# A change to a kernel

A Trainium2 kernel in raw Bass. Each change is traced through the code before it is run; then its result is given, and at the end why.

## The kernel

This version passes the check below.

~~~python
from contextlib import ExitStack
import concourse.bass as bass
from concourse import mybir
F32 = mybir.dt.float32
F32R = mybir.dt.float32r
I32 = mybir.dt.int32
ALU = mybir.AluOpType
ACT = mybir.ActivationFunctionType
AX = mybir.AxisListType.X
D = 128
S = 128
HD = 8
HEADS = 16
GRP = 4
UNIT = 8
SEQ = 2
T = SEQ * S
HID_T = 3
VW = HD + 1
PW = 2 * VW
NQK = 3
EPS = 1e-5
W_SCALE = 1.0 / 127.0
SCORE_SCALE = float(HD) ** -0.5
DMA = 16
K, Q = 0, 1
SLOTS = {K: ((0, 2), (1,)), Q: ((0, 1), (2,))}
MAX_ROWS = slice(3, 128, 16)
def build(nc, x, ctx_T, w_qk, w_vo, columns, bo, w_gu, w_dn, out):
    NB = x.shape[0]
    BT = NB * SEQ
    NU = BT * 2
    with ExitStack() as stack:
        def sb(name, shape, dt=F32):
            return stack.enter_context(nc.sbuf_tensor(name, shape, dt))
        totals = {}
        def sem(name, total):
            s = stack.enter_context(nc.semaphore(name))
            totals[s] = total
            return s
        def wait(eng, s, count):
            count = min(count, totals[s])
            if count > 0:
                eng.wait_ge(s, count)
        def has(m):
            return 0 <= m < NB
        gu_int = sb("gu_int", [D, 2, HID_T, D], I32)
        dn_int = sb("dn_int", [D, HID_T, D], I32)
        wqkT = sb("wqkT", [D, 2, D])
        wvoT = sb("wvoT", [D, 2, D])
        guT = sb("guT", [D, 2, HID_T, D])
        dnT = sb("dnT", [D, HID_T, D])
        ident = sb("ident", [D, D])
        cols = sb("cols", [D, 5])
        bv_wide = sb("bv_wide", [D, D])
        bo_all = sb("bo_all", [D, D])
        tanh_g = sb("tanh_g", [D, 2])
        out_bias = sb("out_bias", [D, D])
        ones_rows = sb("ones_rows", [32, GRP * T], F32R)
        zero_rows = sb("zero_rows", [32, GRP * T], F32R)
        x_all = sb("x_all", [S, NB, SEQ, D])
        c_all = sb("c_all", [D, NB, T])
        stats = sb("stats", [S, 2, 6])
        var_eps = sb("var_eps", [S, 2, SEQ])
        neg_half = sb("neg_half", [S, SEQ])
        rstd = sb("rstd", [S, 2, SEQ])
        xn = sb("xn", [S, SEQ, D])
        xnT = sb("xnT", [D, 2, T])
        qk_hi = sb("qk_hi", [D, 2, 2, T], F32R)
        qk_lo = sb("qk_lo", [D, 2, 2, T], F32R)
        rows = {K: sb("k_rows", [D, NQK, GRP, T], F32R), Q: sb("q_rows", [D, NQK, GRP, T], F32R)}
        v_ones = sb("v_ones", [S, 2, SEQ, HEADS, PW])
        neg_max = sb("neg_max", [S, SEQ, D])
        neg_max_T = sb("neg_max_T", [HEADS, SEQ, 2, S], F32R)
        probs = sb("probs", [S, 2, UNIT, S])
        o_raw = sb("o_raw", [D, T])
        o_inv = sb("o_inv", [S, HEADS])
        o_tok = sb("o_tok", [S, D])
        oT = sb("oT", [D, S])
        xn2 = sb("xn2", [S, SEQ, D])
        xn2T = sb("xn2T", [D, T])
        th = sb("th", [D, HID_T, T])
        up = sb("up", [D, HID_T, T])
        gated = sb("gated", [D, HID_T, T])
        hT = sb("hT", [D, HID_T, T])
        def banks(name, n=1):
            return stack.enter_context(nc.psum_tensor(name, [128, n * 512], F32))
        ps_m = banks("ps_m", 2)
        ps_s = banks("ps_s", 2)
        ps_o = banks("ps_o")
        ps_t = banks("ps_t")
        ps_a = banks("ps_a")
        ps_b = banks("ps_b")
        ffn_bank = [ps_b, ps_a, ps_b]
        x_loaded = [sem(f"x_loaded{m}", DMA) for m in range(NB)]
        c_loaded = [sem(f"c_loaded{m}", DMA) for m in range(NB)]
        w_qk_in = sem("w_qk_in", DMA)
        cols_in = sem("cols_in", DMA)
        w_vo_in = sem("w_vo_in", DMA)
        bo_in = sem("bo_in", DMA)
        w_ffn_in = sem("w_ffn_in", 2 * DMA)
        ones_landed = sem("ones_landed", NQK * DMA)
        zero_landed = sem("zero_landed", NB * DMA)
        spread = {K: sem("k_spread", 3 * NB * DMA), Q: sem("q_spread", 3 * NB * DMA)}
        max_landed = [sem(f"max_landed{b}", NB * 2 * DMA) for b in range(SEQ)]
        stored = sem("stored", NB * DMA)
        ident_set = sem("ident_set", 3)
        rows_set = sem("rows_set", 2)
        neg_max_set = sem("neg_max_set", 1)
        v_cleared = sem("v_cleared", 1)
        v_ones_set = sem("v_ones_set", 2)
        o_cleared = sem("o_cleared", 1)
        tanh_ready = sem("tanh_ready", 1)
        wo_ready = sem("wo_ready", 1)
        bv_set = sem("bv_set", 1)
        bias_summed = sem("bias_summed", 1)
        bias_ready = sem("bias_ready", 1)
        gu_w_ready = sem("gu_w_ready", 1)
        dn_w_ready = sem("dn_w_ready", 1)
        max_scored = sem("max_scored", NU)
        scored = sem("scored", NU)
        av_done = sem("av_done", NU)
        max_turned = sem("max_turned", BT)
        o_turned = sem("o_turned", BT)
        otok_turned = sem("otok_turned", BT)
        proj_done = sem("proj_done", BT)
        xn_turned = sem("xn_turned", NB)
        kq_done = sem("kq_done", 2 * NB)
        v_done = sem("v_done", NB)
        xn2_turned = sem("xn2_turned", NB)
        gu_done = sem("gu_done", NB * HID_T)
        down_done = sem("down_done", NB)
        exp_done = sem("exp_done", NU)
        nm_hi_ready = sem("nm_hi_ready", BT)
        o_raw_ready = sem("o_raw_ready", BT)
        oT_ready = sem("oT_ready", BT)
        v_ready = sem("v_ready", NB)
        xnT_ready = sem("xnT_ready", NB)
        hi_ready = sem("hi_ready", 2 * NB)
        xn2T_ready = sem("xn2T_ready", NB)
        up_ready = sem("up_ready", NB * HID_T)
        th_ready = sem("th_ready", NB * HID_T)
        max_done = sem("max_done", NU)
        nm_lo_ready = sem("nm_lo_ready", BT)
        lo_ready = sem("lo_ready", 2 * NB)
        stats_done = [sem("stats1_done", NB), sem("stats2_done", NB)]
        o_inv_done = sem("o_inv_done", BT)
        o_tok_ready = sem("o_tok_ready", BT)
        x1_ready = sem("x1_ready", BT)
        x2_ready = sem("x2_ready", NB)
        gated_done = sem("gated_done", NB * HID_T)
        var_ready = [sem("var1_ready", NB), sem("var2_ready", NB)]
        rstd_done = [sem("rstd1_done", NB), sem("rstd2_done", NB)]
        centred = [sem("centred1", NB), sem("centred2", NB)]
        xn_ready = sem("xn_ready", NB)
        xn2_ready = sem("xn2_ready", NB)
        res_ready = sem("res_ready", NB)
        h_ready = sem("h_ready", NB * HID_T)
        FIRST, LAST = -3, NB + 2
        block = stack.enter_context(nc.Block())
        @block.sync
        def _(sp):
            def load(m):
                if has(m):
                    sp.dma_start(x_all[:, m], x[m]).then_inc(x_loaded[m], DMA)
                    sp.dma_start(c_all[:, m], ctx_T[m]).then_inc(c_loaded[m], DMA)
            def store(m):
                if has(m):
                    wait(sp, x2_ready, m + 1)
                    sp.dma_start(out[m], x_all[:, m]).then_inc(stored, DMA)
            def place_maxima(m, b):
                if has(m):
                    wait(sp, nm_hi_ready, 2 * m + b + 1)
                    wait(sp, nm_lo_ready, 2 * m + b + 1)
                    for part in range(2):
                        at = 3 + 16 * part
                        sp.dma_start(rows[Q][at:128:32, m % NQK, :, b * S:(b + 1) * S].bitcast(F32),
                                     neg_max_T[:, b, part, :].bitcast(F32)).then_inc(max_landed[b], DMA)
            def spread_rows(m, w, part):
                if has(m):
                    wait(sp, (hi_ready, lo_ready)[part], 2 * m + w + 1)
                    src = (qk_hi, qk_lo)[part]
                    for slot in SLOTS[w][part]:
                        sp.dma_start(rows[w][slot:128:4, m % NQK].bitcast(F32),
                                     src[:, m % 2, w, :].bitcast(F32)).then_inc(spread[w], DMA)
            def clear_max_rows(m):
                if has(m) and m >= NQK:
                    wait(sp, scored, 4 * (m - NQK + 1))
                    sp.dma_start(rows[Q][MAX_ROWS, m % NQK].bitcast(F32),
                                 zero_rows[0:UNIT, :].bitcast(F32)).then_inc(zero_landed, DMA)
            def step(n):
                place_maxima(n, 1)
                spread_rows(n + 2, K, 0)
                spread_rows(n + 2, Q, 0)
                spread_rows(n + 2, K, 1)
                spread_rows(n + 2, Q, 1)
                clear_max_rows(n + 2)
                load(n + 5)
                store(n - 3)
                place_maxima(n + 1, 0)
            sp.dma_start(x_all[:, 0], x[0]).then_inc(x_loaded[0], DMA)
            sp.dma_start(wqkT[:, :, :], w_qk).then_inc(w_qk_in, DMA)
            sp.dma_start(cols[:, :], columns).then_inc(cols_in, DMA)
            sp.dma_start(c_all[:, 0], ctx_T[0]).then_inc(c_loaded[0], DMA)
            load(1)
            sp.wait_ge(rows_set, 2)
            for j in range(NQK):
                sp.dma_start(rows[K][3:128:4, j].bitcast(F32), ones_rows[:, :].bitcast(F32)
                             ).then_inc(ones_landed, DMA)
                sp.dma_start(rows[Q][3:128:4, j].bitcast(F32), zero_rows[:, :].bitcast(F32)
                             ).then_inc(zero_landed, DMA)
            sp.dma_start(wvoT[:, :, :], w_vo).then_inc(w_vo_in, DMA)
            sp.dma_start(bo_all[:, :], bo.partition_broadcast(D)).then_inc(bo_in, DMA)
            sp.dma_start(gu_int[:, :, :, :], w_gu).then_inc(w_ffn_in, DMA)
            sp.dma_start(dn_int[:, :, :], w_dn).then_inc(w_ffn_in, DMA)
            for n in range(FIRST, LAST + 1):
                step(n)
            sp.wait_ge(stored, NB * DMA)
        @block.gpsimd
        def _(pool):
            def normalise(which, m, dst, ready):
                st = stats[:, which, :].rearrange("p (b k) -> p b k", k=3)
                wait(pool, stats_done[which], m + 1)
                pool.tensor_scalar(var_eps[:, which, :], st[:, :, 2], 1.0 / D, EPS, ALU.mult, ALU.add
                                   ).then_inc(var_ready[which], 1)
                pool.tensor_tensor(dst[:, :, :], x_all[:, m], st[:, :, 1].unsqueeze(2).to_broadcast([S, SEQ, D]),
                                   ALU.subtract).then_inc(centred[which], 1)
                wait(pool, var_ready[which], m + 1)
                pool.tensor_tensor(rstd[:, which, :], var_eps[:, which, :], neg_half[:, :], ALU.pow
                                   ).then_inc(rstd_done[which], 1)
                wait(pool, rstd_done[which], m + 1)
                wait(pool, centred[which], m + 1)
                pool.tensor_tensor(dst[:, :, :], dst[:, :, :],
                                   rstd[:, which, :].unsqueeze(2).to_broadcast([S, SEQ, D]),
                                   ALU.mult).then_inc(ready, 1)
            def normalise_inputs(m):
                if has(m):
                    wait(pool, xn_turned, m)
                    normalise(0, m, xn, xn_ready)
            def normalise_x1(m):
                if has(m):
                    wait(pool, xn2_turned, m)
                    normalise(1, m, xn2, xn2_ready)
            def add_bias(m):
                if has(m):
                    wait(pool, bias_ready, 1)
                    pool.tensor_tensor(x_all[:, m], x_all[:, m],
                                       out_bias[:, :].unsqueeze(1).to_broadcast([S, SEQ, D]),
                                       ALU.add).then_inc(res_ready, 1)
            def hidden(m, third):
                if has(m):
                    wait(pool, gated_done, HID_T * m + third + 1)
                    wait(pool, up_ready, HID_T * m + third + 1)
                    wait(pool, down_done, m)
                    pool.tensor_tensor(hT[:, third, :], gated[:, third, :], up[:, third, :],
                                       ALU.mult).then_inc(h_ready, 1)
            def step(n):
                normalise_x1(n - 2)
                normalise_inputs(n + 3)
                add_bias(n)
                hidden(n - 2, 0)
                hidden(n - 2, 1)
                hidden(n - 2, 2)
            pool.memset(ident[:, :], 0.0).then_inc(ident_set, 1)
            pool.wait_ge(ident_set, 1)
            pool.affine_select(out=ident[:, :], in_=ident[:, :], compare_op=ALU.not_equal, fill=1.0, base=0,
                               pattern=[[-1, D]], channel_multiplier=1).then_inc(ident_set, 1)
            pool.memset(neg_half[:, :], -0.5).then_inc(ident_set, 1)
            pool.wait_ge(ident_set, 3)
            for n in range(FIRST, LAST + 1):
                step(n)
        @block.vector
        def _(dve):
            def row_stats(which, m):
                if has(m):
                    if which == 0:
                        wait(dve, x_loaded[m], DMA)
                    else:
                        wait(dve, x1_ready, SEQ * (m + 1))
                    wait(dve, (xn_ready, xn2_ready)[which], m)
                    dve.bn_stats(stats[:, which, :], x_all[:, m].rearrange("p b d -> p d b")
                                 ).then_inc(stats_done[which], 1)
            def row_maxima(m, t):
                if has(m):
                    u, b, e = 4 * m + t, t // 2, 1 - t % 2
                    wait(dve, max_scored, u + 1)
                    wait(dve, max_turned, 2 * (m - 1) + b + 1)
                    dve.tensor_reduce(neg_max[:, b, e * UNIT:(e + 1) * UNIT],
                                      ps_m[:, :].rearrange("p (h k) -> p h k", h=UNIT),
                                      AX, ALU.max, negate=True).then_inc(max_done, 1)
            def maxima_low(m, b):
                if has(m):
                    wait(dve, nm_hi_ready, 2 * m + b + 1)
                    dve.tensor_tensor(neg_max_T[:, b, 1, :], ps_t[0:HEADS, 0:S],
                                      neg_max_T[:, b, 0, :].bitcast(F32), ALU.subtract
                                      ).then_inc(nm_lo_ready, 1)
            def low_part(m, w):
                if has(m):
                    wait(dve, hi_ready, 2 * m + 2)
                    dve.scalar_tensor_tensor(out=qk_lo[:, m % 2, w, :], in0=ps_b[:, T * w:T * (w + 1)],
                                             scalar=cols[:, w:w + 1], in1=qk_hi[:, m % 2, w, :].bitcast(F32),
                                             op0=ALU.add, op1=ALU.subtract).then_inc(lo_ready, 1)
            def first_residual(m, b):
                if has(m):
                    wait(dve, proj_done, 2 * m + b + 1)
                    wait(dve, res_ready, m + 1)
                    dve.tensor_tensor(x_all[:, m, b, :], ps_t[:, 0:D], x_all[:, m, b, :],
                                      ALU.add).then_inc(x1_ready, 1)
            def second_residual(m):
                if has(m):
                    wait(dve, down_done, m + 1)
                    dve.tensor_tensor(x_all[:, m], ps_a[:, 0:T].rearrange("p (s d) -> p s d", s=SEQ),
                                      x_all[:, m], ALU.add).then_inc(x2_ready, 1)
            def normalise(m, b):
                if has(m):
                    s = 2 * m + b
                    o_v = ps_t[:, 0:T].rearrange("p (h w) -> p h w", w=32)
                    both = [ps_t[:, :].ap[0], [32, UNIT], [VW, 2]]
                    den = bass.AP(ps_t[:, :].tensor, HD, both)
                    num = bass.AP(ps_t[:, :].tensor, 0, [*both, [1, HD]])
                    wait(dve, o_turned, s + 1)
                    dve.reciprocal(o_inv[:, :].rearrange("p (h i) -> p h i", i=2), den).then_inc(o_inv_done, 1)
                    wait(dve, o_inv_done, s + 1)
                    wait(dve, otok_turned, s)
                    dve.tensor_tensor(o_tok[:, :].rearrange("p (h i d) -> p h i d", i=2, d=HD), num,
                                      o_inv[:, :].rearrange("p (h i) -> p h i", i=2).unsqueeze(3).to_broadcast(
                                          [S, UNIT, 2, HD]), ALU.mult).then_inc(o_tok_ready, 1)
            def gate(m, third):
                if has(m):
                    c = HID_T * m + third
                    wait(dve, th_ready, c + 1)
                    wait(dve, h_ready, c - 2)
                    dve.scalar_tensor_tensor(out=gated[:, third, :], in0=th[:, third, :], scalar=1.0,
                                             in1=ffn_bank[third][:, 0:T], op0=ALU.add,
                                             op1=ALU.mult).then_inc(gated_done, 1)
            def step(n):
                row_maxima(n + 1, 0)
                maxima_low(n, 1)
                row_stats(0, n + 3)
                low_part(n + 2, K)
                low_part(n + 2, Q)
                second_residual(n - 3)
                row_maxima(n + 1, 1)
                first_residual(n - 1, 0)
                normalise(n - 1, 1)
                row_maxima(n + 1, 2)
                maxima_low(n + 1, 0)
                gate(n - 2, 0)
                row_maxima(n + 1, 3)
                first_residual(n - 1, 1)
                row_stats(1, n - 1)
                gate(n - 2, 1)
                normalise(n, 0)
                gate(n - 2, 2)
            dve.memset(ones_rows[:, :].bitcast(F32), 1.0).then_inc(rows_set, 1)
            dve.memset(zero_rows[:, :].bitcast(F32), 0.0).then_inc(rows_set, 1)
            step(-3)
            dve.memset(neg_max[:, :, :], 0.0).then_inc(neg_max_set, 1)
            dve.memset(v_ones[:, :, :, :, :], 0.0).then_inc(v_cleared, 1)
            dve.memset(ps_o[:, :], 0.0).then_inc(o_cleared, 1)
            dve.wait_ge(v_cleared, 1)
            for i in range(2):
                dve.memset(v_ones[:, :, :, i:HEADS:2, i * VW + HD], 1.0).then_inc(v_ones_set, 1)
            dve.wait_ge(cols_in, DMA)
            step(-2)
            dve.tensor_copy(bv_wide[:, :], cols[:, 2:3].to_broadcast([D, D])).then_inc(bv_set, 1)
            dve.wait_ge(w_vo_in, DMA)
            dve.wait_ge(tanh_ready, 1)
            dve.tensor_scalar(wvoT[:, 1, :], wvoT[:, 1, :], tanh_g[:, 0:1], None, ALU.mult).then_inc(wo_ready, 1)
            dve.wait_ge(bias_summed, 1)
            dve.wait_ge(bo_in, DMA)
            dve.scalar_tensor_tensor(out=out_bias[:, :], in0=bo_all[:, :], scalar=tanh_g[:, 0:1], in1=ps_s[:, 0:D],
                                     op0=ALU.mult, op1=ALU.add).then_inc(bias_ready, 1)
            dve.wait_ge(neg_max_set, 1)
            step(-1)
            dve.wait_ge(w_ffn_in, 2 * DMA)
            dve.tensor_scalar(dnT[:, :, :], dn_int[:, :, :], tanh_g[:, 1:2], 0.5 * W_SCALE, ALU.mult, ALU.mult
                              ).then_inc(dn_w_ready, 1)
            for n in range(FIRST + 3, LAST + 1):
                step(n)
        @block.scalar
        def _(act):
            def exponentials(n, t):
                if has(n):
                    u = 4 * n + t
                    wait(act, scored, u + 1)
                    wait(act, av_done, u - 1)
                    act.activation(probs[:, u % 2, :, :], ps_s[:, :].rearrange("p (h q) -> p h q", h=UNIT),
                                   ACT.Exp, scale=SCORE_SCALE).then_inc(exp_done, 1)
            def maxima_high(m, b):
                if has(m):
                    wait(act, max_turned, 2 * m + b + 1)
                    act.copy(neg_max_T[:, b, 0, :], ps_t[0:HEADS, 0:S]).then_inc(nm_hi_ready, 1)
            def high_part(m, w):
                if has(m):
                    wait(act, kq_done, 2 * m + 2)
                    act.activation(qk_hi[:, m % 2, w, :], ps_b[:, T * w:T * (w + 1)], ACT.Identity,
                                   bias=cols[:, w:w + 1]).then_inc(hi_ready, 1)
            def copy_values(m, b):
                if has(m):
                    s = 2 * m + b
                    wait(act, av_done, 2 * (s + 1))
                    wait(act, o_turned, s)
                    act.copy(o_raw[:, :], ps_o[:, 0:T]).then_inc(o_raw_ready, 1)
            def copy_output(m, b):
                if has(m):
                    s = 2 * m + b
                    wait(act, otok_turned, s + 1)
                    wait(act, proj_done, s)
                    act.copy(oT[:, :], ps_t[:, 0:S]).then_inc(oT_ready, 1)
            def copy_v(m):
                if has(m):
                    wait(act, v_done, m + 1)
                    wait(act, av_done, 4 * (m - 1))
                    dst = v_ones[:, m % 2]
                    act.copy(bass.AP(dst.tensor, dst.offset, [dst.ap[0], [2 * PW, SEQ * HEADS // 2], [PW + VW, 2],
                                                              [1, HD]]),
                             ps_t[:, 0:T].rearrange("p (h i d) -> p h i d", i=2, d=HD)).then_inc(v_ready, 1)
            def copy_inputs(m):
                if has(m):
                    wait(act, xn_turned, m + 1)
                    act.copy(xnT[:, m % 2], ps_a[:, 0:T]).then_inc(xnT_ready, 1)
            def copy_xn2(m):
                if has(m):
                    wait(act, xn2_turned, m + 1)
                    act.copy(xn2T[:, :], ps_a[:, 0:T]).then_inc(xn2T_ready, 1)
            def up_and_tanh(m, third):
                if has(m):
                    c = HID_T * m + third
                    wait(act, gu_done, c + 1)
                    wait(act, h_ready, c - 2)
                    act.copy(up[:, third, :], ffn_bank[third][:, T:2 * T]).then_inc(up_ready, 1)
                    act.activation(th[:, third, :], ffn_bank[third][:, 0:T], ACT.Tanh, scale=0.5).then_inc(th_ready, 1)
            def step(n):
                exponentials(n, 0)
                maxima_high(n, 1)
                high_part(n + 2, K)
                high_part(n + 2, Q)
                copy_values(n - 1, 1)
                copy_output(n - 1, 0)
                exponentials(n, 1)
                copy_xn2(n - 2)
                exponentials(n, 2)
                up_and_tanh(n - 2, 0)
                maxima_high(n + 1, 0)
                copy_values(n, 0)
                copy_output(n - 1, 1)
                exponentials(n, 3)
                up_and_tanh(n - 2, 1)
                copy_v(n + 1)
                up_and_tanh(n - 2, 2)
                copy_inputs(n + 3)
            act.wait_ge(cols_in, DMA)
            act.activation(tanh_g[:, :], cols[:, 3:5], ACT.Tanh).then_inc(tanh_ready, 1)
            step(-3)
            step(-2)
            act.wait_ge(v_ones_set, 2)
            step(-1)
            act.wait_ge(w_ffn_in, 2 * DMA)
            act.activation(guT[:, :, :, :], gu_int[:, :, :, :], ACT.Copy, scale=W_SCALE
                           ).then_inc(gu_w_ready, 1)
            for n in range(FIRST + 3, LAST + 1):
                step(n)
        @block.tensor
        def _(pe):
            def maxima_score(m, t, g):
                b, e = t // 2, 1 - t % 2
                for rr in range(2):
                    r = 32 * (2 * e + rr)
                    mm = pe.matmul(ps_m[:, 512 * rr + S * g:512 * rr + S * (g + 1)],
                                   rows[Q][r:r + 32, m % NQK, g, b * S:(b + 1) * S],
                                   rows[K][r:r + 32, m % NQK, g, b * S:(b + 1) * S], start=True, stop=True)
                if g == GRP - 1:
                    mm.then_inc(max_scored, 1)
            def score(m, t, g):
                b, e = t // 2, t % 2
                for rr in range(2):
                    r = 32 * (2 * e + rr)
                    mm = pe.matmul(ps_s[:, 512 * rr + S * g:512 * rr + S * (g + 1)],
                                   rows[K][r:r + 32, m % NQK, g, b * S:(b + 1) * S],
                                   rows[Q][r:r + 32, m % NQK, g, b * S:(b + 1) * S], start=True, stop=True)
                if g == GRP - 1:
                    mm.then_inc(scored, 1)
            def scores(n, t):
                if has(n + 1):
                    if t == 0:
                        for w in (K, Q):
                            wait(pe, spread[w], 3 * DMA * (n + 2))
                        wait(pe, zero_landed, DMA * (n + 2))
                    wait(pe, max_done, 4 * (n + 1) + t)
                if has(n):
                    if t % 2 == 0:
                        wait(pe, max_landed[t // 2], 2 * DMA * (n + 1))
                    wait(pe, exp_done, 4 * n + t)
                for g in range(GRP):
                    if has(n + 1):
                        maxima_score(n + 1, t, g)
                    if has(n):
                        score(n, t, g)
            def values(n, t):
                if has(n):
                    b, e, u = t // 2, t % 2, 4 * n + t
                    wait(pe, exp_done, u + 1)
                    if t == 0:
                        wait(pe, v_ready, n + 1)
                    if e == 0:
                        wait(pe, o_raw_ready, 2 * n + b)
                    for i in range(2):
                        for c in range(GRP):
                            h = 2 * c + i
                            mm = pe.matmul(ps_o[32 * c:32 * c + PW, S * e:S * (e + 1)],
                                           v_ones[:, n % 2, b, UNIT * e + h, :], probs[:, u % 2, h, :],
                                           start=(i == 0), stop=(i == 1))
                    mm.then_inc(av_done, 1)
            def turn_maxima(m, b):
                if has(m):
                    s = 2 * m + b
                    wait(pe, max_done, 2 * (s + 1))
                    wait(pe, o_tok_ready, s - 2)
                    wait(pe, nm_lo_ready, s)
                    if b == 1:
                        wait(pe, v_ready, m + 1)
                    pe.transpose(ps_t[:, 0:S], neg_max[:, b, :], ident[:, :]).then_inc(max_turned, 1)
            def turn_output(m, b):
                if has(m):
                    s = 2 * m + b
                    wait(pe, o_tok_ready, s + 1)
                    wait(pe, nm_lo_ready, s + 4)
                    pe.transpose(ps_t[:, 0:S], o_tok[:, :], ident[:, :]).then_inc(otok_turned, 1)
            def project_output(m, b):
                if has(m):
                    s = 2 * m + b
                    wait(pe, oT_ready, s + 1)
                    pe.matmul(ps_t[:, 0:D], oT[:, :], wvoT[:, 1, :], start=True, stop=True).then_inc(proj_done, 1)
            def turn_values(m, b):
                if has(m):
                    s = 2 * m + b
                    wait(pe, o_raw_ready, s + 1)
                    wait(pe, x1_ready, s)
                    if b == 0:
                        wait(pe, v_ready, m + 2)
                    for e in range(2):
                        mm = pe.transpose(ps_t[:, S * e:S * (e + 1)], o_raw[:, S * e:S * (e + 1)], ident[:, :])
                    mm.then_inc(o_turned, 1)
            def project_v(m):
                if has(m):
                    wait(pe, c_loaded[m], DMA)
                    wait(pe, nm_lo_ready, SEQ * m + 1)
                    wait(pe, x1_ready, SEQ * (m - 1))
                    for s in range(SEQ):
                        mm = pe.matmul(ps_t[:, D * s:D * (s + 1)], c_all[:, m, S * s:S * (s + 1)], wvoT[:, 0, :],
                                       start=True, stop=True)
                    mm.then_inc(v_done, 1)
            def turn_inputs(m):
                if has(m):
                    wait(pe, xn_ready, m + 1)
                    wait(pe, gated_done, HID_T * (m - 5) + 2)
                    for s in range(SEQ):
                        mm = pe.transpose(ps_a[:, S * s:S * (s + 1)], xn[:, s, :], ident[:, :])
                    mm.then_inc(xn_turned, 1)
            def project_kq(m):
                if has(m):
                    wait(pe, c_loaded[m], DMA)
                    wait(pe, gated_done, HID_T * (m - 4))
                    pe.matmul(ps_b[:, 0:T], wqkT[:, K, :], c_all[:, m], start=True, stop=True).then_inc(kq_done, 1)
                    wait(pe, xnT_ready, m + 1)
                    pe.matmul(ps_b[:, T:2 * T], wqkT[:, Q, :], xnT[:, m % 2], start=True, stop=True
                              ).then_inc(kq_done, 1)
            def turn_xn2(m):
                if has(m):
                    wait(pe, xn2_ready, m + 1)
                    wait(pe, x2_ready, m)
                    wait(pe, xnT_ready, m + 5)
                    for s in range(SEQ):
                        mm = pe.transpose(ps_a[:, S * s:S * (s + 1)], xn2[:, s, :], ident[:, :])
                    mm.then_inc(xn2_turned, 1)
            def gate_and_up(m, third):
                if has(m):
                    c = HID_T * m + third
                    wait(pe, xn2T_ready, m + 1)
                    if third == 0:
                        wait(pe, lo_ready, 2 * (m + 5))
                    elif third == 2:
                        wait(pe, gated_done, c - 1)
                    for w in range(2):
                        mm = pe.matmul(ffn_bank[third][:, T * w:T * (w + 1)], guT[:, w, third, :], xn2T[:, :],
                                       start=True, stop=True)
                    mm.then_inc(gu_done, 1)
            def down(m):
                if has(m):
                    wait(pe, h_ready, HID_T * (m + 1))
                    wait(pe, xnT_ready, m + 6)
                    for s in range(SEQ):
                        for c in range(HID_T):
                            mm = pe.matmul(ps_a[:, D * s:D * (s + 1)], hT[:, c, S * s:S * (s + 1)], dnT[:, c, :],
                                           start=(c == 0), stop=(c == HID_T - 1))
                    mm.then_inc(down_done, 1)
            def step(n):
                scores(n, 0)
                turn_maxima(n, 1)
                project_kq(n + 2)
                values(n - 1, 3)
                down(n - 3)
                turn_output(n - 1, 0)
                scores(n, 1)
                project_output(n - 1, 0)
                values(n, 0)
                turn_xn2(n - 2)
                turn_values(n - 1, 1)
                scores(n, 2)
                gate_and_up(n - 2, 0)
                turn_maxima(n + 1, 0)
                values(n, 1)
                turn_output(n - 1, 1)
                gate_and_up(n - 2, 1)
                scores(n, 3)
                project_output(n - 1, 1)
                project_v(n + 1)
                values(n, 2)
                gate_and_up(n - 2, 2)
                turn_values(n, 0)
                turn_inputs(n + 3)
            pe.wait_ge(ident_set, 2)
            step(-3)
            pe.wait_ge(w_qk_in, DMA)
            step(-2)
            pe.wait_ge(bv_set, 1)
            pe.wait_ge(wo_ready, 1)
            pe.matmul(ps_s[:, 0:D], bv_wide[:, :], wvoT[:, 1, :], start=True, stop=True).then_inc(bias_summed, 1)
            pe.wait_ge(bias_ready, 1)
            pe.wait_ge(ones_landed, NQK * DMA)
            pe.wait_ge(v_ones_set, 2)
            step(-1)
            pe.wait_ge(gu_w_ready, 1)
            pe.wait_ge(dn_w_ready, 1)
            pe.wait_ge(o_cleared, 1)
            for n in range(FIRST + 3, LAST + 1):
                step(n)
def laid_out(x, ctx_1024, g_xattn, g_ffn, L0_xattn_Wq, L0_xattn_bq, L0_xattn_Wk, L0_xattn_bk, L0_xattn_Wv, L0_xattn_bv,
             L0_xattn_Wo, L0_xattn_bo, L0_ffn_w_gate, L0_ffn_w_up, L0_ffn_w_down):
    import numpy as np
    def spread(a):
        return a.reshape(GRP, GRP, HD, -1).transpose(0, 2, 1, 3).reshape(D, -1)
    def thirds(w):
        return w.T.reshape(D, 1, HID_T, D)
    return {
        "x": x.reshape(-1, SEQ, S, D).transpose(0, 2, 1, 3),
        "ctx_T": ctx_1024.reshape(-1, SEQ, S, D).transpose(0, 3, 1, 2).reshape(-1, D, T),
        "w_qk": np.stack([spread(L0_xattn_Wk).T, spread(L0_xattn_Wq).T], 1),
        "w_vo": np.stack([L0_xattn_Wv.T, L0_xattn_Wo.T], 1),
        "columns": np.concatenate([spread(L0_xattn_bk), spread(L0_xattn_bq), L0_xattn_bv.reshape(D, 1),
                                   np.repeat(g_xattn.reshape(1, 1), D, 0), np.repeat(g_ffn.reshape(1, 1), D, 0)], 1),
        "bo": L0_xattn_bo,
        "w_gu": np.concatenate([thirds(L0_ffn_w_gate), thirds(L0_ffn_w_up)], 1),
        "w_dn": L0_ffn_w_down.T.reshape(HID_T, D, D).transpose(1, 0, 2),
    }
def kernel(**inputs):
    import numpy as np
    import concourse.bacc as bacc
    from concourse.bass_utils import run_bass_kernel_spmd
    nc = bacc.Bacc("TRN2", target_bir_lowering=False, num_devices=1)
    arrays, args = {}, []
    for name, a in laid_out(**{k: np.asarray(v) for k, v in inputs.items()}).items():
        a = np.ascontiguousarray(a)
        arrays[f"in_{name}"] = a
        args.append(nc.dram_tensor(f"in_{name}", a.shape, mybir.dt.from_np(a.dtype), kind="ExternalInput").ap())
    shape = arrays["in_x"].shape
    out = nc.dram_tensor("out_x", shape, F32, kind="ExternalOutput").ap()
    build(nc, *args, out)
    result = run_bass_kernel_spmd(nc, [arrays], core_ids=[0])
    return result.results[0]["out_x"].transpose(0, 2, 1, 3).reshape(inputs["x"].shape)
~~~

## The check

Each version is built for the chip and then run in the instruction-level simulator with its race detector on. The run must end, and the outputs must be finite and agree with the reference within bounds. A version can fail by a data race, a semaphore race, a deadlock, NaN or inf, wrong values, a read of memory that it has not written, or a refusal by the build. The simulator fills memory that was never written with NaN and refuses most reads of bytes that still belong to an earlier tile.

## Change 1, to the kernel above

~~~diff
--- before.py
+++ after.py
@@ -60,7 +60,7 @@
         zero_rows = sb("zero_rows", [32, GRP * T], F32R)
         x_all = sb("x_all", [S, NB, SEQ, D])
         c_all = sb("c_all", [D, NB, T])
-        stats = sb("stats", [S, 2, 6])
+        stats = sb("stats", [S, 2, 2, 6])
         var_eps = sb("var_eps", [S, 2, SEQ])
         neg_half = sb("neg_half", [S, SEQ])
         rstd = sb("rstd", [S, 2, SEQ])
@@ -91,7 +91,7 @@
         ps_t = banks("ps_t")
         ps_a = banks("ps_a")
         ps_b = banks("ps_b")
-        ffn_bank = [ps_b, ps_a, ps_b]
+        ffn_bank = [ps_b, ps_a, ps_a]
         x_loaded = [sem(f"x_loaded{m}", DMA) for m in range(NB)]
         c_loaded = [sem(f"c_loaded{m}", DMA) for m in range(NB)]
         w_qk_in = sem("w_qk_in", DMA)
@@ -190,14 +190,14 @@
                                  zero_rows[0:UNIT, :].bitcast(F32)).then_inc(zero_landed, DMA)
             def step(n):
                 place_maxima(n, 1)
+                load(n + 5)
+                clear_max_rows(n + 2)
+                place_maxima(n + 1, 0)
                 spread_rows(n + 2, K, 0)
                 spread_rows(n + 2, Q, 0)
                 spread_rows(n + 2, K, 1)
                 spread_rows(n + 2, Q, 1)
-                clear_max_rows(n + 2)
-                load(n + 5)
-                store(n - 3)
-                place_maxima(n + 1, 0)
+                store(n - 2)
             sp.dma_start(x_all[:, 0], x[0]).then_inc(x_loaded[0], DMA)
             sp.dma_start(wqkT[:, :, :], w_qk).then_inc(w_qk_in, DMA)
             sp.dma_start(cols[:, :], columns).then_inc(cols_in, DMA)
@@ -219,7 +219,7 @@
         @block.gpsimd
         def _(pool):
             def normalise(which, m, dst, ready):
-                st = stats[:, which, :].rearrange("p (b k) -> p b k", k=3)
+                st = stats[:, which, m % 2, :].rearrange("p (b k) -> p b k", k=3)
                 wait(pool, stats_done[which], m + 1)
                 pool.tensor_scalar(var_eps[:, which, :], st[:, :, 2], 1.0 / D, EPS, ALU.mult, ALU.add
                                    ).then_inc(var_ready[which], 1)
@@ -255,18 +255,19 @@
                     pool.tensor_tensor(hT[:, third, :], gated[:, third, :], up[:, third, :],
                                        ALU.mult).then_inc(h_ready, 1)
             def step(n):
-                normalise_x1(n - 2)
-                normalise_inputs(n + 3)
-                add_bias(n)
                 hidden(n - 2, 0)
                 hidden(n - 2, 1)
+                normalise_x1(n - 1)
                 hidden(n - 2, 2)
+                normalise_inputs(n + 4)
+                add_bias(n + 1)
             pool.memset(ident[:, :], 0.0).then_inc(ident_set, 1)
             pool.wait_ge(ident_set, 1)
             pool.affine_select(out=ident[:, :], in_=ident[:, :], compare_op=ALU.not_equal, fill=1.0, base=0,
                                pattern=[[-1, D]], channel_multiplier=1).then_inc(ident_set, 1)
             pool.memset(neg_half[:, :], -0.5).then_inc(ident_set, 1)
             pool.wait_ge(ident_set, 3)
+            normalise_inputs(0)
             for n in range(FIRST, LAST + 1):
                 step(n)
         @block.vector
@@ -277,8 +278,8 @@
                         wait(dve, x_loaded[m], DMA)
                     else:
                         wait(dve, x1_ready, SEQ * (m + 1))
-                    wait(dve, (xn_ready, xn2_ready)[which], m)
-                    dve.bn_stats(stats[:, which, :], x_all[:, m].rearrange("p b d -> p d b")
+                    wait(dve, (xn_ready, xn2_ready)[which], m - 1)
+                    dve.bn_stats(stats[:, which, m % 2, :], x_all[:, m].rearrange("p b d -> p d b")
                                  ).then_inc(stats_done[which], 1)
             def row_maxima(m, t):
                 if has(m):
@@ -334,26 +335,27 @@
                                              in1=ffn_bank[third][:, 0:T], op0=ALU.add,
                                              op1=ALU.mult).then_inc(gated_done, 1)
             def step(n):
+                maxima_low(n, 1)
                 row_maxima(n + 1, 0)
-                maxima_low(n, 1)
-                row_stats(0, n + 3)
+                normalise(n - 1, 1)
+                gate(n - 2, 0)
+                row_stats(0, n + 4)
+                row_maxima(n + 1, 1)
+                first_residual(n - 1, 1)
+                gate(n - 2, 1)
+                maxima_low(n + 1, 0)
                 low_part(n + 2, K)
                 low_part(n + 2, Q)
-                second_residual(n - 3)
-                row_maxima(n + 1, 1)
-                first_residual(n - 1, 0)
-                normalise(n - 1, 1)
                 row_maxima(n + 1, 2)
-                maxima_low(n + 1, 0)
-                gate(n - 2, 0)
-                row_maxima(n + 1, 3)
-                first_residual(n - 1, 1)
                 row_stats(1, n - 1)
-                gate(n - 2, 1)
                 normalise(n, 0)
                 gate(n - 2, 2)
+                row_maxima(n + 1, 3)
+                first_residual(n, 0)
+                second_residual(n - 2)
             dve.memset(ones_rows[:, :].bitcast(F32), 1.0).then_inc(rows_set, 1)
             dve.memset(zero_rows[:, :].bitcast(F32), 0.0).then_inc(rows_set, 1)
+            row_stats(0, 0)
             step(-3)
             dve.memset(neg_max[:, :, :], 0.0).then_inc(neg_max_set, 1)
             dve.memset(v_ones[:, :, :, :, :], 0.0).then_inc(v_cleared, 1)
@@ -415,15 +417,15 @@
                     dst = v_ones[:, m % 2]
                     act.copy(bass.AP(dst.tensor, dst.offset, [dst.ap[0], [2 * PW, SEQ * HEADS // 2], [PW + VW, 2],
                                                               [1, HD]]),
-                             ps_t[:, 0:T].rearrange("p (h i d) -> p h i d", i=2, d=HD)).then_inc(v_ready, 1)
+                             ps_o[:, 0:T].rearrange("p (h i d) -> p h i d", i=2, d=HD)).then_inc(v_ready, 1)
             def copy_inputs(m):
                 if has(m):
                     wait(act, xn_turned, m + 1)
-                    act.copy(xnT[:, m % 2], ps_a[:, 0:T]).then_inc(xnT_ready, 1)
+                    act.copy(xnT[:, m % 2], ps_b[:, T:2 * T]).then_inc(xnT_ready, 1)
             def copy_xn2(m):
                 if has(m):
                     wait(act, xn2_turned, m + 1)
-                    act.copy(xn2T[:, :], ps_a[:, 0:T]).then_inc(xn2T_ready, 1)
+                    act.copy(xn2T[:, :], ps_b[:, 0:T]).then_inc(xn2T_ready, 1)
             def up_and_tanh(m, third):
                 if has(m):
                     c = HID_T * m + third
@@ -432,24 +434,24 @@
                     act.copy(up[:, third, :], ffn_bank[third][:, T:2 * T]).then_inc(up_ready, 1)
                     act.activation(th[:, third, :], ffn_bank[third][:, 0:T], ACT.Tanh, scale=0.5).then_inc(th_ready, 1)
             def step(n):
+                copy_xn2(n - 2)
+                copy_inputs(n + 2)
+                maxima_high(n, 1)
+                copy_values(n - 1, 1)
                 exponentials(n, 0)
-                maxima_high(n, 1)
+                up_and_tanh(n - 2, 0)
+                exponentials(n, 1)
+                copy_output(n - 1, 1)
+                up_and_tanh(n - 2, 1)
+                maxima_high(n + 1, 0)
                 high_part(n + 2, K)
+                copy_values(n, 0)
                 high_part(n + 2, Q)
-                copy_values(n - 1, 1)
-                copy_output(n - 1, 0)
-                exponentials(n, 1)
-                copy_xn2(n - 2)
                 exponentials(n, 2)
-                up_and_tanh(n - 2, 0)
-                maxima_high(n + 1, 0)
-                copy_values(n, 0)
-                copy_output(n - 1, 1)
+                up_and_tanh(n - 2, 2)
+                copy_v(n + 1)
                 exponentials(n, 3)
-                up_and_tanh(n - 2, 1)
-                copy_v(n + 1)
-                up_and_tanh(n - 2, 2)
-                copy_inputs(n + 3)
+                copy_output(n, 0)
             act.wait_ge(cols_in, DMA)
             act.activation(tanh_g[:, :], cols[:, 3:5], ACT.Tanh).then_inc(tanh_ready, 1)
             step(-3)
@@ -503,6 +505,8 @@
                     wait(pe, exp_done, u + 1)
                     if t == 0:
                         wait(pe, v_ready, n + 1)
+                    elif t == 2:
+                        wait(pe, v_ready, n + 2)
                     if e == 0:
                         wait(pe, o_raw_ready, 2 * n + b)
                     for i in range(2):
@@ -516,72 +520,68 @@
                 if has(m):
                     s = 2 * m + b
                     wait(pe, max_done, 2 * (s + 1))
-                    wait(pe, o_tok_ready, s - 2)
+                    wait(pe, x1_ready, s - 2)
                     wait(pe, nm_lo_ready, s)
-                    if b == 1:
-                        wait(pe, v_ready, m + 1)
                     pe.transpose(ps_t[:, 0:S], neg_max[:, b, :], ident[:, :]).then_inc(max_turned, 1)
-            def turn_output(m, b):
-                if has(m):
-                    s = 2 * m + b
-                    wait(pe, o_tok_ready, s + 1)
-                    wait(pe, nm_lo_ready, s + 4)
-                    pe.transpose(ps_t[:, 0:S], o_tok[:, :], ident[:, :]).then_inc(otok_turned, 1)
-            def project_output(m, b):
-                if has(m):
-                    s = 2 * m + b
-                    wait(pe, oT_ready, s + 1)
-                    pe.matmul(ps_t[:, 0:D], oT[:, :], wvoT[:, 1, :], start=True, stop=True).then_inc(proj_done, 1)
             def turn_values(m, b):
                 if has(m):
                     s = 2 * m + b
                     wait(pe, o_raw_ready, s + 1)
+                    wait(pe, nm_lo_ready, s + 3)
                     wait(pe, x1_ready, s)
-                    if b == 0:
-                        wait(pe, v_ready, m + 2)
                     for e in range(2):
                         mm = pe.transpose(ps_t[:, S * e:S * (e + 1)], o_raw[:, S * e:S * (e + 1)], ident[:, :])
                     mm.then_inc(o_turned, 1)
+            def turn_output(m, b):
+                if has(m):
+                    wait(pe, o_tok_ready, 2 * m + b + 1)
+                    pe.transpose(ps_t[:, 0:S], o_tok[:, :], ident[:, :]).then_inc(otok_turned, 1)
+            def project_output(m, b):
+                if has(m):
+                    wait(pe, oT_ready, 2 * m + b + 1)
+                    pe.matmul(ps_t[:, 0:D], oT[:, :], wvoT[:, 1, :], start=True, stop=True).then_inc(proj_done, 1)
             def project_v(m):
                 if has(m):
                     wait(pe, c_loaded[m], DMA)
-                    wait(pe, nm_lo_ready, SEQ * m + 1)
-                    wait(pe, x1_ready, SEQ * (m - 1))
+                    wait(pe, o_cleared, 1)
+                    wait(pe, o_raw_ready, SEQ * m - 1)
                     for s in range(SEQ):
-                        mm = pe.matmul(ps_t[:, D * s:D * (s + 1)], c_all[:, m, S * s:S * (s + 1)], wvoT[:, 0, :],
+                        mm = pe.matmul(ps_o[:, D * s:D * (s + 1)], c_all[:, m, S * s:S * (s + 1)], wvoT[:, 0, :],
                                        start=True, stop=True)
                     mm.then_inc(v_done, 1)
+            def project(m, w):
+                if has(m):
+                    if w == K:
+                        wait(pe, c_loaded[m], DMA)
+                        wait(pe, gated_done, HID_T * (m - 4) + 1)
+                    wait(pe, xnT_ready, m + 1)
+                    src = c_all[:, m] if w == K else xnT[:, m % 2]
+                    pe.matmul(ps_b[:, T * w:T * (w + 1)], wqkT[:, w, :], src, start=True, stop=True
+                              ).then_inc(kq_done, 1)
             def turn_inputs(m):
                 if has(m):
                     wait(pe, xn_ready, m + 1)
-                    wait(pe, gated_done, HID_T * (m - 5) + 2)
+                    wait(pe, lo_ready, 2 * m)
                     for s in range(SEQ):
-                        mm = pe.transpose(ps_a[:, S * s:S * (s + 1)], xn[:, s, :], ident[:, :])
+                        mm = pe.transpose(ps_b[:, T + S * s:T + S * (s + 1)], xn[:, s, :], ident[:, :])
                     mm.then_inc(xn_turned, 1)
-            def project_kq(m):
-                if has(m):
-                    wait(pe, c_loaded[m], DMA)
-                    wait(pe, gated_done, HID_T * (m - 4))
-                    pe.matmul(ps_b[:, 0:T], wqkT[:, K, :], c_all[:, m], start=True, stop=True).then_inc(kq_done, 1)
-                    wait(pe, xnT_ready, m + 1)
-                    pe.matmul(ps_b[:, T:2 * T], wqkT[:, Q, :], xnT[:, m % 2], start=True, stop=True
-                              ).then_inc(kq_done, 1)
             def turn_xn2(m):
                 if has(m):
                     wait(pe, xn2_ready, m + 1)
-                    wait(pe, x2_ready, m)
-                    wait(pe, xnT_ready, m + 5)
+                    wait(pe, lo_ready, 2 * (m + 4))
                     for s in range(SEQ):
-                        mm = pe.transpose(ps_a[:, S * s:S * (s + 1)], xn2[:, s, :], ident[:, :])
+                        mm = pe.transpose(ps_b[:, S * s:S * (s + 1)], xn2[:, s, :], ident[:, :])
                     mm.then_inc(xn2_turned, 1)
             def gate_and_up(m, third):
                 if has(m):
                     c = HID_T * m + third
-                    wait(pe, xn2T_ready, m + 1)
                     if third == 0:
-                        wait(pe, lo_ready, 2 * (m + 5))
-                    elif third == 2:
-                        wait(pe, gated_done, c - 1)
+                        wait(pe, xn2T_ready, m + 1)
+                        wait(pe, xnT_ready, m + 5)
+                    elif third == 1:
+                        wait(pe, x2_ready, m)
+                    else:
+                        wait(pe, gated_done, c)
                     for w in range(2):
                         mm = pe.matmul(ffn_bank[third][:, T * w:T * (w + 1)], guT[:, w, third, :], xn2T[:, :],
                                        start=True, stop=True)
@@ -589,37 +589,37 @@
             def down(m):
                 if has(m):
                     wait(pe, h_ready, HID_T * (m + 1))
-                    wait(pe, xnT_ready, m + 6)
                     for s in range(SEQ):
                         for c in range(HID_T):
                             mm = pe.matmul(ps_a[:, D * s:D * (s + 1)], hT[:, c, S * s:S * (s + 1)], dnT[:, c, :],
                                            start=(c == 0), stop=(c == HID_T - 1))
                     mm.then_inc(down_done, 1)
             def step(n):
+                values(n - 1, 3)
                 scores(n, 0)
-                turn_maxima(n, 1)
-                project_kq(n + 2)
-                values(n - 1, 3)
-                down(n - 3)
-                turn_output(n - 1, 0)
+                turn_values(n - 1, 1)
+                gate_and_up(n - 2, 0)
+                values(n, 0)
                 scores(n, 1)
-                project_output(n - 1, 0)
-                values(n, 0)
-                turn_xn2(n - 2)
-                turn_values(n - 1, 1)
-                scores(n, 2)
-                gate_and_up(n - 2, 0)
+                turn_output(n - 1, 1)
+                gate_and_up(n - 2, 1)
+                project(n + 2, K)
+                project_output(n - 1, 1)
+                project(n + 2, Q)
                 turn_maxima(n + 1, 0)
                 values(n, 1)
-                turn_output(n - 1, 1)
-                gate_and_up(n - 2, 1)
-                scores(n, 3)
-                project_output(n - 1, 1)
+                scores(n, 2)
+                turn_values(n, 0)
+                gate_and_up(n - 2, 2)
                 project_v(n + 1)
                 values(n, 2)
-                gate_and_up(n - 2, 2)
-                turn_values(n, 0)
+                scores(n, 3)
+                turn_output(n, 0)
+                down(n - 2)
+                project_output(n, 0)
                 turn_inputs(n + 3)
+                turn_xn2(n - 1)
+                turn_maxima(n + 1, 1)
             pe.wait_ge(ident_set, 2)
             step(-3)
             pe.wait_ge(w_qk_in, DMA)
~~~

### Trace

1. Hunks in order. `stats` gains a parity axis. `ffn_bank` puts the last third in ps_a. Sync: loads, zeroing and maxima move ahead of the spreads, and `store(n - 2)`. Pool: `normalise_x1(n - 1)`, `normalise_inputs(n + 4)`, `add_bias(n + 1)`, and a prologue `normalise_inputs(0)`. Vector: new order, with a prologue `row_stats(0, 0)`. Scalar: v is read from ps_o, xn from ps_b's high half, xn2 from ps_b's low half, in a new order. Tensor: `project_kq` is split, v goes to ps_o, several waits are changed, and the order is new.

2. Stats. `row_stats` waits ready >= m-1, so stats for m-2 were consumed before slot m%2 is rewritten. Pool increments `ready` on the last op, which waits on rstd_done and centred, so both readers of the slot are finished. `var_eps` for m is written while the pow of m-1 might still read it; the pool program waits rstd_done m before the final multiply of m-1, so it is closed.

3. Startup deadlock. Sync step(-3): load(2), then K spread for m=-1, nothing. Vector prologue stats 0, step(-3) stats 1, step(-2) stats 2. Pool prologue normalises 0; step(-3) `normalise_inputs(1)` waits xn_turned 1. Tensor step(-3) `turn_inputs(0)` gives it. Scalar step(-2) `copy_inputs(0)` comes before `high_part(0)`. Tensor step(-2): project(0,K) waits w_qk_in and xnT_ready 1, then project Q, later `turn_inputs(1)` waits lo_ready 2. Vector step(-2) low_part(0) follows hi_ready 2. That closes.

4. Vector step(-2) also runs `row_stats(0,2)`, which waits xn_ready 1, before low_part(0). xn_ready 1 comes from the pool prologue, needing only stats 0. Does anything in tensor step(-2) wait on later vector work? `turn_inputs(1)` waits xn_ready 2, and that waits xn_turned 1. No cycle.

5. Pool `add_bias(n + 1)` runs first at n=-1, waiting bias_ready. Before it, step(-1) has `normalise_inputs(3)`, which waits xn_turned 3 and so tensor step(-1)'s `turn_inputs(2)`. Tensor waits bias_ready before step(-1), and vector issues the bias after step(-2). Vector step(-1) has `row_stats(0,3)`, waiting xn_ready 2, available at pool step(-3). No cycle there.

6. add_bias(m) against readers of x_all[:, m]. Pool subtracts m in `normalise_inputs(m)` earlier, and completion was awaited through centred. Vector's bn_stats of m finished before stats_done. The bias of 0 runs at n=-1, after both.

7. Step -1, tensor: `values(-2,3)` is skipped, `scores(-1,0)` computes maxima for 0 and waits spread 3*16 of each w. Sync step(-2) spreads m=0. zero_landed min(16, total): the wait is DMA*(n+2)=16 at n=-1, and `zero_landed` receives NQK=3 initial DMAs. The passing code has that same wait, but rows[Q] slot 0 needs its own clear. Sync issues `clear_max_rows` only for m>=3, so counts are 16, 32, 48 from three initial DMAs. That is unchanged by the diff and the initial three are issued long before; the new order only moves later clears.

8. The clear at m=3 in sync step(1): it waits scored 4, which is scores(0,3). Now it is before `spread_rows(3)`, whereas before it came after. `place_maxima(n + 1, 0)` at step(1) writes slot 2 for m=2, a different slot. Spread for m=3 overwrites slot 0 of rows[K] and rows[Q]; its hazard is reads by score(0) and maxima_score(0). Before, the order guard was lo_ready/hi_ready chains; now the scored wait precedes the spread as well.

9. Sync cycle test at step(n): place_maxima(n,1) waits nm_lo 2n+2. Vector does `maxima_low(n,1)` first in step n, after turn_maxima(n,1) at the end of tensor step n-1 and scalar `maxima_high(n,1)`. clear(n+2) waits scored 4n, the end of step n-1. place_maxima(n+1,0) waits maxima_low(n+1,0) in step n, which needs turn_maxima(n+1,0) in tensor step n, needing max_done 2*(2n+3)=4n+6, that is row_maxima(n+1,1). Maxima of n+1 need spread n+1 from sync step n-1. Then the spread of n+2 follows. Does anything tensor does before turn_maxima need spread n+2? No. Score(n,2) waits max_landed[1] n+1, from the first line. Closed.

10. Tensor/scalar/vector in step n. Scalar: copy_xn2(n-2) needs turn_xn2(n-2), done in tensor step n-1 (`turn_xn2(n - 1)`). copy_inputs(n+2) needs turn_inputs(n+2), tensor step n-1. maxima_high(n,1) needs turn_maxima(n,1), tensor step n-1. copy_values(n-1,1) waits av_done 4n, which is values(n-1,3), first in tensor step n, waiting exp_done 4n from scalar step n-1. Closed.

11. Tensor then does scores(n,0): max_done 4(n+1) from vector step n-1, max_landed[0] n+1 from sync step n-1. turn_values(n-1,1), with s=2n-1, waits o_raw 2n, nm_lo 2n+2 and x1_ready 2n-1. nm_lo 2n+2 is the first vector line. x1_ready 2n-1 is first_residual(n-1,0), vector step n-1. Vector normalise(n-1,1) needs o_turned 2n; row_maxima(n+1,0) before it needs max_scored from scores(n,0). Closed.

12. gate_and_up(n-2,0) goes to ps_b and waits xn2T n-1 and xnT n+3. copy_inputs(n+2) gives n+3. It writes both halves of ps_b. Did low_part readers of ps_b finish? turn_xn2(m) waited lo_ready 2(m+4) = 2(n+2), meaning low parts through index n+1. Index n+1 was projected in step n-1, so these are all. Project(n+2,K) then waits gated_done 3(n-2)+1, and gate third 0 also needs th_ready, which follows the up copy on Scalar. Is up's read finished? `act.copy(up...)` precedes the Tanh on ScalarE; th's completion with in-order FIFO covers the earlier copy, and the Tensor matmul starts after gated. The passing code relies on the same gated chain, and project Q into the high half is further behind.

13. Bank collisions on ps_b: turn_inputs(n+3) writes the high half, then turn_xn2(n-1) the low half, both on Tensor at the end of step n. turn_inputs(m) waits lo_ready 2m = 2(n+3), covering low parts through n+2, projected in step n. In step n+1 copy_xn2(n-1) reads only after turn_xn2's increment. copy_inputs reads the high half after xn_turned. Tensor's turn_inputs(n+3) finishes, then turn_xn2 could write ps_b while Scalar's copy_inputs(n+3) reads; Scalar first issues copy_xn2(n-1), which waits xn2_turned, so for has(n-1) the read comes after.

14. When n-1 is outside the range (n<=0), no turn_xn2 exists and no conflict exists. At n=-2, turn_inputs(1), then step(-1): project(1,K) waits xnT_ready 2, so the copy is finished before ps_b is written. That explains xnT_ready moved ahead of K. For high n, where has(n+3) fails, gate 0 waits a capped xnT. Fine.

15. project Q against Scalar: high_part waits kq_done 2m+2, both. low_part waits hi_ready 2m+2, both, so Scalar and Vector do not share the bank. Closed by those two lines.

16. ps_a: thirds 1 and 2 plus down. gate_and_up(m,1) waits x2_ready m, so second_residual(m-1) has drained ps_a. Third 2 waits gated_done c = 3m+2, so gate 1 has read it. down(m) waits h_ready 3(m+1), after every gate and up. Within a third, Scalar copies and Vector gate are split by th_ready. Vector's gate for third 1 waits th. No other reader is left on ps_a.

17. Gate order on vector step n: gate 0 after normalise(n-1,1), gate 1 after first_residual(n-1,1). Tensor gate_and_up(n-2,1) comes after turn_output(n-1,1). first_residual(n-1,1) needs project_output(n-1,1), which follows project(n+2,K), waiting gated 3(n-2)+1, gate 0: earlier on vector. oT_ready 2n is from scalar copy_output(n-1,1), after exponentials(n,1), which need scores(n,1), earlier. But up_and_tanh(n-2,0) precedes that and needs gate_and_up(n-2,0), earlier. exponentials(n,1) waits av_done 4n: satisfied. Closed.

18. scores(n,1) waits max_done 4n+5, row_maxima(n+1,0); exp_done 4n+1. values(n,0) needs v_ready n+1 from step n-1, o_raw 2n. scores(n,2): max_done 4n+6, exp_done 4n+2. turn_maxima(n+1,0), s=2n+2: x1_ready 2n, which is first_residual(n-1,1); nm_lo 2n+2; max_done 4n+6, which is row_maxima(n+1,1). On Vector row_maxima(n+1,1) waits max_turned 2n+b+1 with b=0: 2n+1, done. All earlier.

19. Vector's maxima_low(n+1,0) follows gate 1, needing tanh 1 from scalar before maxima_high. Low_part needs hi Q, after copy_values(n,0) which needs av_done 4n+2, values(n,1), needing exp 4n+2. Tensor reaches it. Then scores(n,2) needs exp_done 4n+2. turn_values(n,0), s=2n: nm_lo 2n+3, x1 2n. Good. row_maxima(n+1,2) needs max_turned 2n+2, which is from step n-1.

20. gate_and_up(n-2,2) waits gated 2. project_v(n+1) in ps_o waits o_raw 2n+1: values(n,0..1) drained. It writes all 128 partitions' columns 0:256. Scalar copy_v follows tanh 2, ahead of exponentials(n,3). values(n,2) waits exp 4n+3, then v_ready n+2, so the copy is over before ps_o is overwritten. v_ones slot (n+1)%2 was last read by values(n-1,3): copy_v waits av_done 4n. Closed.

21. ps_o values use `start=(i == 0)` on partitions 32c..32c+17, while o_raw copies all rows. Unwritten rows used to be zero from the memset; now they hold v residue, finite. turn_values moves each partition into a column, and normalise reads only columns 32c+0..17. The residue lands in unread columns of ps_t. Accumulation: first matmul per quadrant has start set; four quadrants are independent. Fine.

22. project_v(0) at n=-1 waits o_cleared, so the vector memset of ps_o is ordered; o_raw wait of -1 is skipped. copy_v's `v_ones_set` wait precedes step(-1). Weights: wvoT's value half is read in project_v after `wo_ready`, thus after w_vo_in. In step(-1), gate/down parts are skipped.

23. turn_output(n,0) waits o_tok 2n+1, after normalise(n,0). Vector's normalise(n,0) is behind row_stats(1,n-1), which waits xn2_ready n-2, from normalise_x1(n-2) in pool step n-1. Ready. Scalar copy_output(n,0) is last, then project_output(n,0), and first_residual(n,0) waits res_ready n+1 from add_bias in pool step n-1. But row_maxima(n+1,3) comes before it, needing scores(n,3), which waits exp 4n+3 and max_done 4n+7. Fine.

24. down(n-2) sits on Tensor between turn_output(n,0) and project_output(n,0). It needs hidden thirds from Pool: hidden 2 follows normalise_x1(n-1), which waits stats of n-1 and xn2_turned n-1 (from tensor step n-1). gate 2 precedes on Vector. second_residual then runs. Pool's `hidden` waits down_done m = n-2, from step n-1. Closed.

25. Pool order at the tail of step n: normalise_inputs(n+4) waits xn_turned n+4, that is turn_inputs(n+3) in tensor step n, which waits lo_ready 2(n+3). turn_xn2(n-1) needs xn2_ready n from earlier in pool step n. add_bias(n+1) comes last. No back edge.

26. ps_t chain: turn_maxima(n+1,1), s=2n+3, waits x1 2n+1, first_residual(n,0), and nm_lo 2n+3, max_done 4n+8. turn_values(n,1) next step waits nm_lo 2n+4. turn_output overwrites ps_t after o_tok; project_output after oT. First_residual reads before x1. o_raw: copy_values waits o_turned s. oT: copy waits proj_done s. o_tok: waits otok_turned s. Closed. nm_T slot reuse: maxima_high(m,b) writes neg_max_T[b,0] while place_maxima(m-1,b) DMAs may read. Is that ordered? max_turned(m,b) waits max_done for m; the score(m-1) waits max_landed[b] 32m. For b=0, maxima_high(n+1,0) follows exponentials(n,1), needing scores(n,0..1), after max_landed[0] of n. For b=1, maxima_high(n+1,1) in step n+1 follows exponentials(n,3), which needs max_landed[1] of n. Closed.

27. qk_hi slot reuse, the moved spreads: high_part(n+2) rewrites slot n%2, last spread for m=n. In scalar step n nothing directly waits spread n, but maxima_score(n) needed spread 3*16*(n+1) in scores(n-1,0), and exponentials(n-1,0) come after it. qk_lo on Vector follows hi_ready. Can the spread count be met by different DMAs? Spread n+1 is issued only after hi_ready n+1, and the count 48(n+1) could be partly met by m=n+1 DMAs still with m=n's outstanding. The hi of n+1 comes in scalar step n-1 after exponentials(n-1,1), which follow the wait in scores(n-1,0). So spread n+1 is issued after the wait; closed.

28. zero_landed: scores(n,0) waits 16(n+2); clear(n+2) is now issued in sync step n after scored 4n, the end of tensor step n-1. It can be issued before the wait 16(n+2) in scores(n,0), which expects clear n+1. At n=2: waits 64 expects clear(3), issued in sync step 1; clear(4) in sync step 2 waits scored 8, while place_maxima(2,1) precedes. Could clear(4) be in flight before scores(2,0)'s wait is met, so that different increments meet it? Clear(4) needs scored 8, met when scores(1,3) ends, before scores(2,0). Before the change, clear(4) sat behind spread(4), whose hi/lo came after exponentials(2,1) and hence after scores(2,0)'s wait.

29. Does another chain now confirm clear(3) before clear(4) issues? place_maxima(2,0) in sync step 1 targets slot 2, with no zero wait. load(n+5) has none. Nothing on SP waits zero_landed. So at the wait for 64, up to 80 can be in flight: engine increments of clear(4) can substitute for missing ones of clear(3), and DMA completion is not FIFO per issuing engine. The hazard needs NB>=5: clear(4) exists only if m=4 < NB. The value of NB comes from unprinted input shapes; `gated_done` terms with m-4 and `xnT_ready, m + 5` suggest several blocks. `seqx` gives no number.

30. Could clear(4) be excluded by an ordering through the rows themselves? Spread(3) in sync step 1 follows clear(3) but is waited under `spread`, a different semaphore. Same-queue order does not put all of clear(3)'s increments ahead of clear(4)'s. The initial three clears share the semaphore at wait 16 and 32: all issued before, and the passing version passes with it. Is that a semaphore race there? At n=-1 the wait is for 16, and three initial DMAs count on that semaphore. The detector accepts that, so either it treats one queue's increments as ordered, or it looks only at total order of the issuing engine. That weakens the finding: same issuer, same queue, same semaphore, increments in order.

31. Weighing. Every bank handover on ps_a, ps_b, ps_o and ps_t closed on a wait, and no wait cycle was found. The one looser place is `zero_landed` with `clear_max_rows(n + 2)` ahead of the spreads; the passing kernel already waits 16 and 32 with 48 issued on that semaphore, so the check evidently tolerates same-queue mixing. The riskiest new access is v in ps_o, closed by `wait(pe, v_ready, n + 2)` ahead of values(n,2). The forecast is a pass, with a semaphore race as the main alternative.

Verdict before the run: it passes the check (chance of passing: 71 in 100).

### Result

The version failed with a semaphore race.

~~~text
SemaphoreRace: SP (I-148) increments semaphore 138:zero_landed from 64 to 80 and is not ordered after PE (I-3021)'s wait for it >= 64, which can be met by SP (I-126) (incremented it to 64) and also by this update: on hardware the wait may pass after either.
~~~

## Trying a fix

Steps 28 and 29 found it; step 31 wrongly dismissed it. SP I-126 is clear(3), 48 to 64; I-148 is clear(4), 64 to 80; I-3021 is the wait in scores(2,0). Clear(4) needs an ordering after that wait, which place_maxima(3, 0) already has; clear(3) gains the same against 48.

~~~diff
--- before.py
+++ after.py
@@ -192,6 +192,6 @@
                 place_maxima(n, 1)
                 load(n + 5)
+                place_maxima(n + 1, 0)
                 clear_max_rows(n + 2)
-                place_maxima(n + 1, 0)
                 spread_rows(n + 2, K, 0)
                 spread_rows(n + 2, Q, 0)
~~~

`place_maxima(n + 1, 0)` waits `nm_hi_ready` 2n+3, which follows `turn_maxima(n + 1, 0)` and therefore PE's zero_landed wait in `scores(n, 0)`. The clear now issues after that wait and still before the spreads. Only `scores(n + 1, 0)` needs its count, so no cycle appears. Counts and space are unchanged. The remaining risk is a second fault hidden in the many reordered bank handovers, which close on recounting. Chance of passing: 87 in 100.

The patched version passed the check.

The pass confirms that the swap cures the race: clear(4) now cannot issue until PE has passed its wait. The patched version was not run on a chip. It gives up only the clear's place ahead of `place_maxima(n + 1, 0)`; the clear stays before the spreads.

## Why change 1 failed

A later increment is safe when it is ordered after the wait, or after the increments that the wait counted. One queue does not supply the second. Before the change the spreads, through `project_kq(n + 2)`, and `place_maxima(n, 1)` supplied the first. The Trainium skill's DMA page says that unused engines' increments come at once, and this clear covers eight rows. So increments of clear(4) can stand in for missing ones of clear(3), and the wait for 64 alone no longer proves that the rows which `maxima_score(3, ...)` reads are cleared.

The trace in hindsight. Step 30 threw away a fault that steps 28 and 29 had traced: "The detector accepts that, so either it treats one queue's increments as ordered". That was inferred from the passing kernel's waits of 16 and 32, not from any rule, and it contradicts step 29's own correct remark that completion is not FIFO per issuing engine. The three initial DMAs differ: they are issued before the main loop, while clear(4) is a later increment that the old order held back until PE had passed the wait. Why the checker accepts the initial three is not settled by what is printed. Comparing what precedes `clear_max_rows(n + 2)` in the two sync orders, and which PE step feeds it, was enough; the patched version needed only that one line moved.

Step 29 also treated five blocks as open; the count in the message confirms them. Step 28 misstates the old order: `high_part` followed `exponentials(n, 0)`, not `exponentials(2,1)`. The ordering after `scores(2, 0)` still holds. Step 23 is off by one, without effect: `xn2_ready` at n-2 comes from `normalise_x1(n - 3)` in pool step n-2. Step 31 repeats step 30's error.

To carry over. When a change lets a DMA that increments a cumulative semaphore issue earlier, check that some wait still holds it back until the consumer has passed its wait for the previous count, or until the increments which that wait counts have all arrived. A similar wait that passes elsewhere in the passing kernel does not excuse it.
